# A change to a kernel

A Trainium2 kernel in raw Bass. Each change is traced through the code before it is run; then its result is given, and at the end why.

## The inputs

From the reference program:

~~~python
kernel_name = 'mk_gnn_resnorm_d4_gnn_r8_42ed6c'
~~~

The reference program's inputs, by name, type and shape:

~~~text
x: float32 [6250, 128]
src: int32 [206250]
dst: int32 [206250]
edge_attr_128: float32 [206250, 128]
L0_gnn_W: float32 [8, 128, 16]
L0_gnn_a: float32 [8, 32, 1]
L0_gnn_eb_w: float32 [8, 128]
L0_gnn_eb_b: float32 [8]
L0_gnn_eg_w: float32 [128, 128]
L0_gnn_eg_b: float32 [128]
L0_gnn_ln_g: float32 [128]
L0_gnn_ln_b: float32 [128]
L1_gnn_kernel: float32 [128, 128]
L1_gnn_kernel_attention: float32 [256, 1]
L2_gnn_global_feat: float32 [1, 128]
L2_gnn_W_c: float32 [384, 128]
L2_gnn_b_c: float32 [128]
L2_gnn_W1: float32 [128, 128]
L2_gnn_b1: float32 [128]
L2_gnn_W2: float32 [128, 128]
L2_gnn_b2: float32 [128]
L2_gnn_W3: float32 [128, 128]
L2_gnn_b3: float32 [128]
L3_gnn_W: float32 [128, 128]
L3_gnn_att: float32 [4, 64]
~~~

## The kernel

This version passes the check below. Parts that the changes do not touch are left out, as marked.

~~~python
from contextlib import ExitStack
import concourse.bass as bass
from concourse import mybir
ALU = mybir.AluOpType
ACT = mybir.ActivationFunctionType
F32 = mybir.dt.float32
I32 = mybir.dt.int32
BF16 = mybir.dt.bfloat16
AX = mybir.AxisListType
ds = bass.ds
P = 128
C = 128
# ... lines 13 to 15 left out
NBX = NB + 1
NP = NB * P
TE = -(-E // P)
G = 4
GE = TE // G
TR = -(-TE // P) * P
KR = TR // P
# ... lines 23 to 26 left out
W = 136
X8 = 8
RW = 132
KE = GE + NB - 1
# ... lines 31 to 39 left out
def stage_constants(nc, v):
    s_set, s_cp, s_io, s_pe = v.sem("c_set"), v.sem("c_cp"), v.sem("c_io"), v.sem("c_iota")
    with nc.Block() as block:
        @block.gpsimd
        def _(pool):
            nc.gpsimd.iota(v.iota_i[:, :], [[1, P]], base=0, channel_multiplier=0).then_inc(s_io, 1)
            nc.gpsimd.iota(v.part_i[:, :], [[0, 1]], base=0, channel_multiplier=1).then_inc(s_io, 1)
            nc.gpsimd.iota(v.blk_i[:, :], [[P, NBX]], base=0, channel_multiplier=0).then_inc(s_io, 1)
            nc.gpsimd.iota(v.stepn_i[:, :], [[1, 512]], base=0, channel_multiplier=0).then_inc(s_io, 1)
        @block.sync
        def _(sp):
            sp.wait_ge(s_set, 7)
            half = (TR * P - E) // 2
            for row, keys, at in ((v.src_row, v.src, 0), (v.dst_row, v.dst, 1)):
                sp.dma_start(row[:, at:at + E], keys[None, :]).then_inc(v.s_in, 16)
                for first in (E + at, E + at + half):
                    sp.dma_start(row[:, first:first + half], v.padrow[:, :]).then_inc(v.s_in, 16)
            for row in (v.dst_row, v.sorted_row):
                sp.dma_start(row[:, 0:1], v.blank[:, 0:1]).then_inc(v.s_in, 16)
                sp.dma_start(row[:, TR * P + 1:TR * P + 2], v.blank[:, 0:1]).then_inc(v.s_in, 16)
            sp.dma_start(v.X[:, 0:NB - 1, :],
                         v.x[0:(NB - 1) * P, :].rearrange("(b p) c -> p b c", p=P)).then_inc(v.s_in, 16)
            sp.dma_start(v.X[0:TAIL, NB - 1, :], v.x[(NB - 1) * P:N, :]).then_inc(v.s_in, 16)
# ... lines 63 to 67 left out
        def _(dve):
            nc.vector.memset(v.X[:, NB - 1:NBX, :], 0.0).then_inc(s_set, 1)
# ... lines 70 to 81 left out
            nc.vector.tensor_scalar(v.ident[:, :], v.iota[:, :], v.part[:, 0:1], None,
# ... lines 83 to 90 left out
def stage_weights(nc, v, name, w_dram, wt_dram, vectors, rhs):
    s_z, s_d, s_p, s_e = v.sem(name + "_z"), v.sem(name + "_d"), v.sem(name + "_p"), v.sem(name + "_e")
    with ExitStack() as mem:
        wt = mem.enter_context(nc.sbuf_tensor(name + "_wt", [P, C], F32))
        ab = mem.enter_context(nc.sbuf_tensor(name + "_ab", [P, 2 * X8], F32))
        ps = mem.enter_context(nc.psum_tensor(name + "_ps", [P, 512], F32))
        with nc.Block() as block:
            @block.vector
            def _(dve):
                nc.vector.memset(ab[:, :], 0.0).then_inc(s_z, 1)
                dve.wait_ge(s_p, 1)
                nc.vector.tensor_copy(rhs[:, C:C + 2 * X8], ps[:, 0:2 * X8]).then_inc(s_e, 1)
            @block.sync
            def _(sp):
                sp.dma_start(wt[:, :], wt_dram).then_inc(s_d, 16)
                sp.dma_start(rhs[:, 0:C], w_dram).then_inc(s_d, 16)
                sp.wait_ge(s_z, 1)
                for row, first, n, col in vectors:
                    sp.dma_start(ab[first:first + n, col:col + 1], row).then_inc(s_d, 16)
            @block.tensor
# ... lines 111 to 178 stand in the diff
    t, end = 0, max(lag + items for _, lag, items in parts)
    while t < end:
        live = [p for p in parts if t < p[1] + p[2]]
        steady = t % ring == 0 and all(t - lag >= ring for _, lag, _ in live)
        turns = (min(lag + items for _, lag, items in live) - t) // ring if steady else 0
        if turns > 1:
            with eng.Fori(0, turns) as i:
                for r in range(ring):
                    for fn, lag, _ in live:
                        at = t + r - lag
                        fn(i * ring + at, at % ring, i + at // ring)
            t += turns * ring
        else:
            for fn, lag, items in live:
                if t >= lag:
                    fn(t - lag, (t - lag) % ring, (t - lag) // ring)
            t += 1
def later(item, by=RING):
    return not isinstance(item, int) or item >= by
def chain(eng, sem):
    count = [0]
    def link(ins):
        count[0] += 1
        ins.then_inc(sem, 1)
        eng.wait_ge(sem, count[0])
# ... lines 204 to 209 stand in the diff
        sb = lambda n, s, d=F32: mem.enter_context(nc.sbuf_tensor(name + n, s, d))
        first_i, first = sb("_fi", [P, 1], I32), sb("_f", [P, 1])
        started, row = sb("_st", [P, 512]), sb("_row", [1, 2, 512])
        ps = mem.enter_context(nc.psum_tensor(name + "_ps", [P, 512], F32))
        ps2 = mem.enter_context(nc.psum_tensor(name + "_ps2", [P, 512], F32))
        with nc.Block() as block:
            @block.tensor
            def _(pe):
                nc.tensor.matmul(ps[0:NBX, 0:1], count[:, 0:NBX], v.ones[:, 0:1], start=True,
                                 stop=True).then_inc(s_pe, 1)
                pe.wait_ge(s_dve, 5)
                nc.tensor.matmul(ps2[0:1, :], v.ones[0:NBX, 0:1], started[0:NBX, :], start=True,
                                 stop=True).then_inc(s_pe, 1)
            @block.vector
            def _(dve):
# ... lines 225 to 235 left out
                link(nc.vector.tensor_scalar(row[:, 1, :], ps2[0:1, :], -1.0, None, ALU.add))
                link(nc.vector.tensor_tensor(row[:, 0, :], v.stepn[0:1, :], row[:, 1, :], ALU.subtract))
                link(nc.vector.tensor_copy(flat(steps[:, :, :]), flat(row[:, :, :])))
def stage_count_dst(nc, v, count):
    s = v.sem("cnt")
    with nc.sbuf_tensor("cnt_junk", [P, TR], F32) as junk, nc.Block() as block:
        @block.vector
        def _(dve):
            for b in range(NBX):
                if b:
                    dve.wait_ge(s, b)
                nc.vector.tensor_scalar(junk[:, :], v.dstk[:, :], float(b * P), None, ALU.is_lt, ALU.add,
                                        accum_out=count[:, b:b + 1]).then_inc(s, 1)
# ... lines 249 to 253 left out
class Blocks:
    def __init__(self, nc, eng, steps, groups, lag, ring):
        self.nc, self.eng, self.steps, self.groups, self.lag, self.ring = nc, eng, steps, groups, lag, ring
# ... lines 257 to 261 left out
    def again(self, k, u):
        if isinstance(k, int) or u + self.lag >= self.ring:
# ... lines 264 to 267 left out
def stage_expand(nc, v, name, keys, steps, n_steps, groups, width, per_edge, scatter=None, gather=None):
    s_zero, s_oh, s_t, s_oht = v.sem(name + "_z"), v.sem(name + "_oh"), v.sem(name + "_t"), v.sem(name + "_oht")
    s_got, s_add = v.sem(name + "_got"), v.sem(name + "_add")
    R = 8
    with ExitStack() as mem:
        sb = lambda n, s, d=F32: mem.enter_context(nc.sbuf_tensor(name + n, s, d))
        oh = sb("_oh", [P, R, G, P])
        oht = sb("_oht", [P, R, G * P])
        pst = [mem.enter_context(nc.psum_tensor(f"{name}_pt{u}", [P, 512], F32)) for u in range(4)]
        psx = [mem.enter_context(nc.psum_tensor(f"{name}_px{u}", [P, 512], F32)) for u in range(4)]
# ... lines 278 to 281 left out
        with nc.Block() as block:
            if scatter:
                @block.gpsimd
                def _(pool):
                    scatter.pool(pool)
                @block.sync
                def _(sp):
                    scatter.sync(sp)
            if gather:
                @block.gpsimd
                def _(pool):
                    gather.pool(pool)
                @block.sync
                def _(sp):
                    gather.sync(sp)
            @block.vector
            def _(dve):
# ... lines 299 to 301 left out
                def onehot(k, u, use):
                    g, b = blocks.load(k, u)
                    if later(k, R):
                        dve.wait_ge(s_t, k - R + 1)
# ... lines 306 to 309 left out
                def add(k, u, use):
# ... lines 311 to 317 left out
                    nc.vector.tensor_tensor(here, here, psx[u % 4][:, 0:G * X8].rearrange(
                        "p (g c) -> p g c", g=G)[:, :, 0:width], ALU.add).then_inc(s_add, 1)
                side = [(gather.scores(dve), 1, GS)] if gather else []
                pipeline(dve, n_steps, (onehot, 0), (add, 3), *side, ring=R)
            @block.tensor
            def _(pe):
                def turn(k, u, use):
                    pe.wait_ge(s_oh, k + 1)
                    if later(k, 4):
                        pe.wait_ge(s_oht, k - 3)
                    for j in range(G):
                        last = nc.tensor.transpose(pst[u % 4][:, j * P:(j + 1) * P], oh[:, u, j, :], v.ident[:, :])
                    last.then_inc(s_t, 1)
                def look(k, u, use):
# ... lines 332 to 335 left out
                    for j in range(G):
                        last = nc.tensor.matmul(psx[u % 4][:, j * X8:(j + 1) * X8], oht[:, u, j * P:(j + 1) * P],
                                                flat(v.scores[:, ds(b, 1), :]), start=True, stop=True)
                    last.then_inc(s_got, 1)
                pipeline(pe, n_steps, (turn, 0), (look, 2), ring=R)
            @block.scalar
            def _(act):
                nc.scalar.preload_act_table(ACT.Copy)
                def copy(k, u, use):
                    act.wait_ge(s_t, k + 1)
                    if later(k, R):
                        act.wait_ge(s_got, k - R + 1)
                    nc.scalar.activation(oht[:, u, :], pst[u % 4][:, :], ACT.Copy).then_inc(s_oht, 1)
                side = [(gather.index(act), 0, GS)] if gather else []
                pipeline(act, n_steps, *side, (copy, 0), ring=R)
def stage_histogram(nc, v, hist):
    s_split, s_oh, s_mm, s_end = v.sem("h_split"), v.sem("h_oh"), v.sem("h_mm"), v.sem("h_end")
    R = 4
    with ExitStack() as mem:
        sb = lambda n, s, d=F32: mem.enter_context(nc.sbuf_tensor("h" + n, s, d))
# ... lines 356 to 358 left out
        ps = mem.enter_context(nc.psum_tensor("h_ps", [P, 512], F32))
        with nc.Block() as block:
            @block.vector
            def _(dve):
# ... lines 363 to 376 left out
                pipeline(dve, GE, (onehots, 0), ring=R)
# ... lines 378 to 380 left out
            def _(pe):
# ... lines 382 to 388 left out
                pipeline(pe, GE, (count, 0), ring=R)
                nc.tensor.matmul(ps[:, 0:NBX], v.zeros[:, :], v.zeros[:, 0:NBX], start=False,
                                 stop=True).then_inc(s_end, 1)
def stage_bases(nc, v, hist, run, below):
    s, s_pe = v.sem("b_dve"), v.sem("b_pe")
    with ExitStack() as mem:
        sb = lambda n, s, d=F32: mem.enter_context(nc.sbuf_tensor("b" + n, s, d))
        h1, tot, incl, zr = sb("_h1", [P, NBX]), sb("_tot", [P, NBX]), sb("_incl", [P, NBX]), sb("_z", [P, NBX])
        ps = mem.enter_context(nc.psum_tensor("b_ps", [P, 512], F32))
        with nc.Block() as block:
# ... lines 399 to 410 left out
            def _(pe):
                pe.wait_ge(s, 2)
                nc.tensor.matmul(ps[:, 0:NBX], v.before[:, :], h1[:, :], start=True, stop=True)
                nc.tensor.matmul(ps[:, 64:64 + NBX], v.ones[:, :], h1[:, :], start=True, stop=True).then_inc(s_pe, 1)
def stage_gate_and_rank(nc, v, e_score, gated, run, posf):
    sem = v.sem
    R = 4
# ... lines 418 to 424 left out
    with ExitStack() as mem:
        sb = lambda n, s, d=F32: mem.enter_context(nc.sbuf_tensor("gr" + n, s, d))
        pb = lambda n, s, d=F32: mem.enter_context(nc.psum_tensor("gr" + n, s, d))
        H = G // 2
        wg, b1, b3 = sb("_wg", [P, W]), sb("_b1", [1, 4, H * W]), sb("_b3", [1, 3, H * W], BF16)
        bias, ones = sb("_bias", [3, H * W], BF16), sb("_ones", [3, P], BF16)
        ident = sb("_ident", [P, P], BF16)
        eT, idx, xg = sb("_eT", [P, R, G * P]), sb("_idx", [P, R, G], I32), sb("_xg", [P, R, G, W])
        gate, y, es = sb("_gate", [P, R, G, C]), sb("_y", [P, R, G, C]), sb("_es", [P, R, G, X8])
# ... lines 434 to 437 left out
        pst, psu, psq, psl = pb("_pst", [P, 512], BF16), pb("_psu", [P, 512]), pb("_psq", [P, 512]), pb("_psl", [P, 512])
# ... lines 439 to 441 left out
        with nc.Block() as block:
            @block.sync
            def _(sp):
                sp.dma_start(wg[:, 0:C], v.eg_wt).then_inc(s_w, 16)
                sp.dma_start(wg[:, C:W], v.eb_wt).then_inc(s_w, 16)
                for h in range(H):
                    sp.dma_start(b1[:, 0, h * W:h * W + C], v.eg_b).then_inc(s_w, 16)
                    sp.dma_start(b1[:, 0, h * W + C:(h + 1) * W], v.eb_b).then_inc(s_w, 16)
# ... lines 450 to 452 left out
                def load(g, u, use):
                    if later(g, R):
                        sp.wait_ge(s_gpe, g - R + 1)
                    n = E - g * G * P if isinstance(g, int) and g == GE - 1 else G * P
                    sp.dma_start(eT[:, u, 0:n], v.attr_t[:, ds(g * (G * P), n)]).then_inc(s_eT[u], 16)
                def store(g, u, use):
                    sp.wait_ge(s_y, g + 1)
                    sp.dma_start(y_out[:, ds(g * G, G), :], y[:, u, :, :]).then_inc(s_ys[u], 16)
                pipeline(sp, GE, (load, 0), (store, 3), ring=R)
                for u in range(R):
                    sp.wait_ge(s_ys[u], 16 * ((GE - u + R - 1) // R))
            @block.gpsimd
            def _(pool):
                pool.sem_inc(s_one, 1)
                def gather(g, u, use):
# ... lines 468 to 471 left out
                    for j in range(G):
                        nc.gpsimd.indirect_dma_start(
                            out=xg[:, u, j, :], out_offset=None, in_=v.table[:, :],
                            in_offset=bass.IndirectOffsetOnAxis(ap=idx[:, u, j:j + 1], axis=0)
                        ).wait_op(s_one, 1, "sem-ge").then_inc(s_xg[u], 16)
                pipeline(pool, GE, (gather, 0), ring=R)
            @block.tensor
            def _(pe):
# ... lines 480 to 482 left out
                def gates(g, u, use):
# ... lines 484 to 487 left out
                    for h in range(2):
                        nc.tensor.matmul(psg[u % 2][:, h, 0:H * W], ones[:, :], bias[:, :], start=True, stop=False)
                        for j in range(H):
                            last = nc.tensor.matmul(psg[u % 2][:, h, j * W:(j + 1) * W],
# ... lines 492 to 494 left out
                def counts(g, u, use):
# ... lines 496 to 500 left out
                    for j in range(G):
                        nc.tensor.transpose(pst[:, j * P:(j + 1) * P], ohlo[:, u, j, :], ident[:, :])
# ... lines 503 to 527 left out
                pipeline(pe, GE, (gates, 0), (lookups, 3), (same, 1), (counts, 0), ring=R)
            @block.scalar
            def _(act):
                nc.scalar.preload_act_table(ACT.Sigmoid)
                def index(g, u, use):
                    if later(g, R):
                        act.wait_ge(s_xg[u], use * (16 * G))
                    act.wait_ge(s_one, 1)
                    nc.scalar.activation(idx[:, u, :], v.srci[:, ds(g * G, G)], ACT.Copy).then_inc(s_idx, 1)
                def sigmoid(g, u, use):
                    if later(g, R):
                        act.wait_ge(s_y, g - R + 1)
                    act.wait_ge(s_gpe, g + 1)
                    nc.scalar.activation(
                        halves(gate[:, u, :, :]),
                        psg[u % 2][:, :, 0:H * W].rearrange("p b (t c) -> p b t c", t=H)[:, :, :, 0:C],
                        ACT.Sigmoid).then_inc(s_gact, 1)
                def turned(g, u, use):
                    if later(g, R):
                        act.wait_ge(s_look, g - R + 1)
                        act.wait_ge(s_q, g - R + 1)
# ... lines 549 to 555 stand in the diff
                dve.wait_ge(s_w, 16 * (2 + 2 * H))
                link = chain(dve, s_split)
                link(nc.vector.tensor_copy(b3[:, 0, :], b1[:, 0, :]))
                link(nc.vector.tensor_tensor(b1[:, 1, :], b1[:, 0, :], b3[:, 0, :], ALU.subtract))
                link(nc.vector.tensor_copy(b3[:, 1, :], b1[:, 1, :]))
                link(nc.vector.tensor_tensor(b1[:, 2, :], b1[:, 1, :], b3[:, 1, :], ALU.subtract))
                link(nc.vector.tensor_copy(b3[:, 2, :], b1[:, 2, :]))
                link(nc.vector.memset(ones[:, :], 1.0))
                link(nc.vector.tensor_copy(ident[:, :], v.ident[:, :]))
                def onehots(g, u, use):
                    if later(g, R):
                        dve.wait_ge(s_look, g - R + 1)
                        dve.wait_ge(s_mul, g - R + 1)
                    nc.vector.tensor_tensor(ohlo[:, u, :, :], v.iota[:, None, :].broadcast_to([P, G, P]),
                                            v.lo[:, ds(g * G, G), None].broadcast_to([P, G, P]),
                                            ALU.is_equal).then_inc(s_oh, 1)
# ... lines 572 to 594 left out
                def position(g, u, use):
                    dve.wait_ge(s_mul, g + 1)
                    nc.vector.tensor_reduce(posf[:, ds(g * G, G)], mul[:, u % 2, :, :], AX.X, ALU.add).then_inc(s_pos, 1)
                def gated_rows(g, u, use):
# ... lines 599 to 605 left out
                    nc.vector.tensor_tensor(
                        halves(es[:, u, :, :]),
                        psg[u % 2][:, :, 0:H * W].rearrange("p b (t c) -> p b t c", t=H)[:, :, :, C:W],
                        halves(xg[:, u, :, C:W]), ALU.add).then_inc(s_es, 1)
                def scores(g, u, use):
# ... lines 611 to 613 left out
                pipeline(dve, GE, (running, 1), (gated_rows, 1), (choose, 4), (onehots, 0), (earlier, 2),
                         (scores, 2), (position, 4), ring=R)
                dve.wait_ge(s_run, GE + 1)
                nc.vector.tensor_copy(run[:, :], cnt[:, (GE - 1) % R, G, :])
class Scatter:
    R = 4
    def __init__(self, nc, v, posi, runi, posf, run, rows_out, ranges):
# ... lines 621 to 623 left out
        self.s_sc = [v.pool_dma_sem(f"s_sc{u}") for u in range(self.R)]
        self.s_loop = v.pool_dma_sem("s_loop")
        s_pos = v.sem("s_pos")
        with nc.Block() as block:
            @block.vector
            def _(dve):
                for (first, count), to in zip(ranges, posi):
                    nc.vector.tensor_copy(to[:, :], posf[:, first * G:(first + count) * G]).then_inc(s_pos, 1)
                nc.vector.tensor_copy(self.runi[:, :], run[:, :]).then_inc(s_pos, 1)
    def buffers(self, mem):
# ... lines 634 to 638 left out
        self.name = f"sc{self.part}"
        self.part += 1
        sb = lambda n, s, d=F32: mem.enter_context(nc.sbuf_tensor(self.name + n, s, d))
# ... lines 642 to 646 left out
    def sync(self, sp):
        nc, v, R, er = self.nc, self.v, self.R, self.er
# ... lines 649 to 655 left out
        def load(n, u, use):
            g = n + self.first
            if later(n, R):
                sp.wait_ge(self.s_sc[u], self.done[u] + use * (16 * G))
            if isinstance(g, int) and g == GE - 1:
# ... lines 661 to 664 left out
        pipeline(sp, self.count, (load, 0), ring=R)
        if self.loops is not None:
            sp.wait_ge(self.s_pad, 16 * (TS - LP))
    def pool(self, pool):
        nc, v, R, er, idx = self.nc, self.v, self.R, self.er, self.idx
        posi = self.posi[self.part - 1]
        pool.sem_inc(self.s_one, 1)
# ... lines 672 to 686 left out
        def scatter(n, u, use):
            g = n + self.first
            if later(n, R):
                pool.wait_ge(self.s_sc[u], self.done[u] + use * (16 * G))
# ... lines 691 to 693 left out
            pool.wait_ge(self.s_ld[u], (use * 16 + 16) + (16 if isinstance(g, int) and g == GE - 1 else 0))
            pool.wait_ge(self.s_idx, n * 2 + 2)
            for j in range(G):
# ... lines 697 to 699 left out
                ).wait_op(self.s_one, 1, "sem-ge").then_inc(self.s_sc[u], 16)
        pipeline(pool, self.count, (scatter, 0), ring=R)
        for u in range(R):
            pool.wait_ge(self.s_sc[u], self.total(u))
# ... lines 704 to 707 left out
def stage_flags(nc, v, name, row_dram, fl):
# ... lines 709 to 711 left out
    with ExitStack() as mem:
        sb = lambda m, sh, d=I32: mem.enter_context(nc.sbuf_tensor(name + m, sh, d))
        cur, prev, nxt = sb("_c", [P, KR, P]), sb("_p", [P, KR, P]), sb("_n", [P, KR, P])
        a4 = sb("_a4", [P, 2, KR, H], F32)
        ps = [mem.enter_context(nc.psum_tensor(f"{name}_ps{d}", [P, 4, 512], F32)) for d in range(2)]
        view = lambda off: row_dram[:, off:off + n].rearrange("a (k r p) -> r (a k) p", r=P, p=P)
        with nc.Block() as block:
            @block.sync
            def _(sp):
                sp.dma_start(cur[:, :, :], view(1)).then_inc(s_ld, 16)
                sp.dma_start(prev[:, :, :], view(0)).then_inc(s_ld, 16)
                sp.dma_start(nxt[:, :, :], view(2)).then_inc(s_ld, 16)
# ... lines 724 to 742 left out
            def _(pe):
                pe.wait_ge(s, 10)
                for d in range(2):
                    for k in range(KR):
                        last = nc.tensor.transpose(ps[d][0:H, k // 4, (k % 4) * P:(k % 4 + 1) * P], a4[:, d, k, :],
                                                   v.ident[:, :])
                last.then_inc(s_pe, 1)
def stage_turn(nc, v, name, heads, source, target):
    s_t, s_c = v.sem(name + "_t"), v.sem(name + "_c")
    with ExitStack() as mem:
        ps = [mem.enter_context(nc.psum_tensor(f"{name}_ps{u}", [P, 512], F32)) for u in range(4)]
        jobs = [(h, k) for h in range(heads) for k in range(KR)]
        with nc.Block() as block:
            @block.tensor
            def _(pe):
                for n, (h, k) in enumerate(jobs):
                    if n >= 4:
                        pe.wait_ge(s_c, n - 3)
                    nc.tensor.transpose(ps[n % 4][:, 0:P], source(h, k), v.ident[:, :]).then_inc(s_t, 1)
            @block.scalar
            def _(act):
                for n, (h, k) in enumerate(jobs):
                    act.wait_ge(s_t, n + 1)
                    nc.scalar.activation(target(h, k), ps[n % 4][:, 0:P], ACT.Copy).then_inc(s_c, 1)
class Segments:
    DVE = 9
    def __init__(self, nc, v, mem, name, fl):
        self.nc, self.v, self.fl, self.heads = nc, v, fl, fl.heads
        H = fl.heads
        sb = lambda m, sh: mem.enter_context(nc.sbuf_tensor(name + m, sh, F32))
        self.V = sb("_V", [P, H, 1 + TR])
        self.before, self.behind = sb("_bef", [P, H, TR]), sb("_beh", [P, H, TR])
# ... lines 775 to 779 left out
    def psum(self, mem):
        self.ps = [mem.enter_context(self.nc.psum_tensor(f"{self.name}_psc{d}", [P, 4, 512], F32)) for d in range(2)]
# ... lines 782 to 786 left out
    def dve(self, dve, it):
        nc, fl, V = self.nc, self.fl, self.V
        at = lambda n: dve.wait_ge(self.s, it * self.DVE + n)
        rows = lambda ap: ap.rearrange("p (k c) -> p k c", c=P)
# ... lines 791 to 799 left out
        for h in range(self.heads):
            nc.vector.tensor_tensor(self.ends[:, 0, :, h], rows(self.before[:, h, :])[:, :, P - 1],
                                    rows(V[:, h, 1:1 + TR])[:, :, P - 1], ALU.max)
            last = nc.vector.tensor_copy(self.ends[:, 1, :, h], rows(self.behind[:, h, :])[:, :, 0])
# ... lines 804 to 815 left out
        for d, (g, to) in enumerate(((fl.gf, self.before), (fl.gb, self.behind))):
            for h in range(self.heads):
                for k in range(KR):
                    here = rows(to[:, h, :])[:, k, :]
# ... lines 820 to 823 left out
    def pe(self, pe, it):
        nc, v = self.nc, self.v
        pe.wait_ge(self.s, it * self.DVE + 3)
        for d in range(2):
            for k in range(KR):
                last = nc.tensor.transpose(self.ps[d][0:self.heads, k // 4, (k % 4) * P:(k % 4 + 1) * P],
                                           self.ends[:, d, k, :], v.ident[:, :])
# ... lines 831 to 833 left out
        for d in range(2):
            for k in range(KR):
                last = nc.tensor.transpose(self.ps[d][:, 0, k * H:(k + 1) * H],
                                           self.carry[d][:, d + k * P:d + (k + 1) * P], v.ident[0:H, 0:H])
# ... lines 838 to 850 left out
            def _(dve):
                seg.dve_setup(dve, s0)
                dve.wait_ge(s0, 3)
                seg.dve(dve, 0)
                nc.vector.tensor_tensor(seg.before[:, :, :], seg.before[:, :, :], seg.behind[:, :, :],
                                        ALU.max).then_inc(s1, 1)
                dve.wait_ge(s1, 1)
                nc.vector.tensor_tensor(seg.before[:, :, :], seg.V[:, :, 1:1 + TR], seg.before[:, :, :],
                                        ALU.subtract).then_inc(s1, 1)
            @block.tensor
            def _(pe):
                seg.pe(pe, 0)
            @block.scalar
            def _(act):
                act.wait_ge(s1, 2)
                nc.scalar.activation(seg.behind[:, :, :], seg.before[:, :, :], ACT.Exp).then_inc(s2, 1)
# ... lines 867 to 908 left out
            def _(pe):
                seg.pe(pe, 0)
                with pe.Fori(1, top) as it:
                    seg.pe(pe, it)
            @block.scalar
            def _(act):
                act.wait_ge(s1, 2)
                nc.scalar.activation(orig[:, :, :], orig[:, :, :], ACT.Exp).then_inc(s2, 1)
        stage_turn(nc, v, name + "t", H, lambda h, k: seg.before[:, h, k * P:(k + 1) * P],
                   lambda h, k: e[:, k * P:(k + 1) * P, first_head + h])
def stage_aggregate(nc, v, name, rows, keys, steps, n_steps, groups, weights, heads, acc, scatter=None):
    R = 8
# ... lines 921 to 923 left out
    with ExitStack() as mem:
# ... lines 925 to 928 left out
        ps = [mem.enter_context(nc.psum_tensor(f"{name}_ps{u}", [P, 512], F32)) for u in range(4)]
# ... lines 930 to 932 left out
        with nc.Block() as block:
            if scatter:
                @block.gpsimd
                def _(pool):
                    scatter.pool(pool)
                @block.sync
                def _(sp):
                    scatter.sync(sp)
# ... lines 941 to 969 left out
            def _(act):
                nc.scalar.preload_act_table(ACT.Copy)
                def load(k, u, use):
# ... lines 973 to 979 left out
                    nc.scalar.activation(wrow[:, u, :, C:width], weights[:, ds(g * G, G), 0:heads],
                                         ACT.Copy).then_inc(s_wc, 1)
# ... lines 982 to 1006 left out
def stage_update(nc, v, name, acc, heads, floor, inner):
    s, s_rt, s_sq, s_ex, s_gb = (v.sem(f"{name}_{n}") for n in ("dve", "rt", "sq", "ex", "gb"))
    with ExitStack() as mem:
# ... lines 1010 to 1014 left out
        with nc.Block() as block:
            if inner == "norm":
                @block.sync
                def _(sp):
                    sp.dma_start(gb[:, 0, :], v.ln_g.broadcast_to([P, C])).then_inc(s_gb, 16)
                    sp.dma_start(gb[:, 1, :], v.ln_b.broadcast_to([P, C])).then_inc(s_gb, 16)
            @block.vector
            def _(dve):
                link = chain(dve, s)
                def act_sqrt(x):
                    dve.sem_inc(s_rt, 1)
# ... lines 1026 to 1043 left out
                if inner == "elu":
                    link(nc.vector.tensor_scalar(T[:, :, :], Z[:, :, :], 0.0, None, ALU.min))
                    dve.sem_inc(s_ex, 1)
# ... lines 1047 to 1054 left out
            def _(act):
                if inner == "elu":
                    act.wait_ge(s_ex, 1)
                    nc.scalar.activation(T[:, :, :], T[:, :, :], ACT.Exp).then_inc(s_sq, 1)
                for n in range(1 + (inner == "norm")):
                    act.wait_ge(s_rt, n + 1)
                    nc.scalar.activation(r[:, :], r[:, :], ACT.Sqrt).then_inc(s_sq, 1)
# ... lines 1062 to 1065 left out
        def _(dve):
            nc.vector.memset(x[:, :, :], 0.0).then_inc(s, 1)
# ... lines 1068 to 1071 left out
        def _(dve):
            nc.vector.scalar_tensor_tensor(e, e, 0.2, e, ALU.mult, ALU.max).then_inc(s, 1)
def stage_clipped_attention(nc, v, keys, steps, acc):
    R = 8
    sem = v.sem
    s_z, s_idx, s_oh, s_t, s_oht, s_got = (sem("ca_" + n) for n in ("z", "idx", "oh", "t", "oht", "got"))
# ... lines 1078 to 1081 left out
    ROW = C + 1 + C
    groups = GS
    with ExitStack() as mem:
# ... lines 1085 to 1087 left out
        t = sb("_t", [P, R, 3, G])
        row = sb("_row", [P, R, G, ROW])
        pst, psx, ps = ([mem.enter_context(nc.psum_tensor(f"ca_{n}{u}", [P, 512], F32)) for u in range(2)]
                        for n in ("pt", "px", "ps"))
        src = v.sorted.rearrange("(t p) c -> p t c", p=P)
        with nc.Block() as block:
            @block.sync
            def _(sp):
                def load(k, u, use):
                    g, _ = step_of(nc, sp, steps, k, groups)
                    if later(k, R):
                        sp.wait_ge(s_mm, k - R + 1)
                    sp.dma_start(row[:, u, :, C + 1:ROW], src[:, ds(g * G, G), 0:C]).then_inc(s_at[u], 16)
                pipeline(sp, KS, (load, 0), ring=R)
            @block.gpsimd
            def _(pool):
                pool.sem_inc(s_one, 1)
# ... lines 1105 to 1115 left out
            def _(act):
                def index(k, u, use):
# ... lines 1118 to 1121 left out
                    nc.scalar.activation(idx[:, u, :], v.dsti[:, ds(g * G, G)], ACT.Copy).then_inc(s_idx, 1)
                def turned(k, u, use):
                    act.wait_ge(s_t, k + 1)
                    if later(k, R):
                        act.wait_ge(s_got, k - R + 1)
                    nc.scalar.activation(oht[:, u, :], pst[u % 2][:, :], ACT.Copy).then_inc(s_oht, 1)
                def weigh(k, u, use):
# ... lines 1129 to 1131 left out
                    nc.scalar.activation(row[:, u, :, C], t[:, u, 2, :], ACT.Exp).then_inc(s_exp, 1)
# ... lines 1133 to 1176 left out
            def _(pe):
                def turn(k, u, use):
                    pe.wait_ge(s_oh, k + 1)
                    if later(k):
                        pe.wait_ge(s_oht, k - 1)
                    for j in range(G):
                        last = nc.tensor.transpose(pst[u % 2][:, j * P:(j + 1) * P], oh[:, u, j, :], v.ident[:, :])
                    last.then_inc(s_t, 1)
# ... lines 1185 to 1203 left out
class Gather:
    R = 4
# ... lines 1206 to 1208 left out
    def buffers(self, mem):
        nc, v, R, name = self.nc, self.v, self.R, self.name
        self.s_idx, self.s_one, self.s_cp = v.sem(name + "_idx"), v.sem(name + "_one"), v.sem(name + "_cp")
        self.s_xg = [v.pool_dma_sem(f"{name}_xg{u}") for u in range(R)]
        self.s_st = [v.sem(f"{name}_st{u}") for u in range(R)]
        self.idx = mem.enter_context(nc.sbuf_tensor(name + "_idx", [P, R, G], I32))
        self.xg = mem.enter_context(nc.sbuf_tensor(name + "_xg", [P, R, G, W], F32))
    def index(self, act):
        def index(g, u, use):
# ... lines 1218 to 1221 left out
            self.nc.scalar.activation(self.idx[:, u, :], self.idx_all[:, ds(g * G, G)],
                                      ACT.Copy).then_inc(self.s_idx, 1)
        return index
    def pool(self, pool):
        nc, v, R = self.nc, self.v, self.R
        pool.sem_inc(self.s_one, 1)
        def gather(g, u, use):
            if later(g, R):
                pool.wait_ge(self.s_st[u], use * 16)
# ... lines 1231 to 1237 left out
        pipeline(pool, GS, (gather, 0), ring=R)
    def scores(self, dve):
        def scores(g, u, use):
# ... lines 1241 to 1246 left out
    def sync(self, sp):
        out = self.rows_out.rearrange("(t p) c -> p t c", p=P)
        def store(g, u, use):
            sp.wait_ge(self.s_xg[u], use * (16 * G) + 16 * G)
            sp.dma_start(out[:, ds(g * G, G), :], self.xg[:, u, :, 0:C]).then_inc(self.s_st[u], 16)
        pipeline(sp, GS, (store, 0), ring=self.R)
        for u in range(self.R):
            sp.wait_ge(self.s_st[u], 16 * ((GS - u + self.R - 1) // self.R))
def stage_sorted_keys(nc, v, taking):
    s_ld, s, s_t, s_c, s_st = (v.sem("k_" + n) for n in ("ld", "dve", "t", "c", "st"))
    with ExitStack() as mem:
        meta = mem.enter_context(nc.sbuf_tensor("k_meta", [P, TS, RW - C], F32))
        rows = mem.enter_context(nc.sbuf_tensor("k_rows", [P, KR, P], I32))
        ps = [mem.enter_context(nc.psum_tensor(f"k_ps{u}", [P, 512], F32)) for u in range(2)]
        view = v.sorted.rearrange("(t p) c -> p t c", p=P)
        with nc.Block() as block:
            @block.sync
            def _(sp):
                for n in range(KR):
                    sp.dma_start(meta[:, n * P:(n + 1) * P, :], view[:, n * P:(n + 1) * P, C:RW]).then_inc(s_ld, 16)
                sp.wait_ge(s_c, KR)
                sp.dma_start(v.sorted_row[:, 1:1 + TS * P].rearrange("a (k r p) -> r (a k) p", r=P, p=P),
                             rows[:, :, :]).then_inc(s_st, 16)
                sp.wait_ge(s_st, 16)
            @block.vector
            def _(dve):
# ... lines 1273 to 1279 left out
                for k in range(KR):
                    dve.wait_ge(s_t, k + 1)
                    nc.vector.tensor_copy(rows[:, k, :], ps[k % 2][:, 0:P]).then_inc(s_c, 1)
            @block.tensor
            def _(pe):
                pe.wait_ge(s, 1)
                for k in range(KR):
                    if k >= 2:
                        pe.wait_ge(s_c, k - 1)
                    nc.tensor.transpose(ps[k % 2][:, 0:P], v.srck[:, k * P:(k + 1) * P], v.ident[:, :]).then_inc(s_t, 1)
# ... lines 1290 to 1293 left out
        def _(dve):
            link = chain(dve, s)
            e2, o2 = flat(e[:, :, :]), flat(other[:, :, :])
            link(nc.vector.tensor_tensor(e2, e2, o2, ALU.add))
            link(nc.vector.scalar_tensor_tensor(e2, e2, 0.2, e2, ALU.mult, ALU.max))
def stage_mlp(nc, v, aggr):
    NX = NBX * P
# ... lines 1301 to 1304 left out
    with ExitStack() as mem:
        sb = lambda n, sh, d=F32: mem.enter_context(nc.sbuf_tensor("m" + n, sh, d))
        wt = {n: sb("_" + n, [P, C]) for n in names}
        gf, bc, b1, b2, b3 = sb("_gf", [P, 1]), sb("_bc", [P, 1]), sb("_b1", [P, 1]), sb("_b2", [P, 1]), sb("_b3", [1, C])
        xt, at, cc = sb("_xt", [P, NX]), sb("_at", [P, NX]), sb("_cc", [P, 1])
# ... lines 1310 to 1312 left out
            def _(sp):
                for n, src in (("wx", v.Wc[0:C, :]), ("wa", v.Wc[C:2 * C, :]), ("wg", v.Wc[2 * C:3 * C, :]),
                               ("m1", v.M1), ("m2", v.M2), ("m3", v.M3)):
                    sp.dma_start(wt[n][:, :], src).then_inc(s_w, 16)
                for t, src in ((gf, v.gf), (bc, v.bc), (b1, v.m1b), (b2, v.m2b), (b3, v.m3b)):
                    sp.dma_start(t[:, :], src).then_inc(s_w, 16)
            @block.tensor
            def _(pe):
                pe.wait_ge(s_w, 16 * 11)
                nc.tensor.matmul(psg[:, 0:1], wt["wg"][:, :], gf[:, :], start=True, stop=True).then_inc(s_z, 1)
            @block.vector
            def _(dve):
                dve.wait_ge(s_z, 1)
                nc.vector.tensor_tensor(cc[:, :], psg[:, 0:1], bc[:, :], ALU.add).then_inc(s_z, 1)
        def transposed(name, source, target):
            s_x, s_t, s_c = v.sem(name + "_x"), v.sem(name + "_t"), v.sem(name + "_c")
            with ExitStack() as m2:
                xs = m2.enter_context(nc.sbuf_tensor(name + "_xs", [P, RING, C], F32))
                ps = [m2.enter_context(nc.psum_tensor(f"{name}_ps{u}", [P, 512], F32)) for u in range(RING)]
                with nc.Block() as block:
                    @block.vector
                    def _(dve):
                        def stage(b, u, use):
                            if later(b):
                                dve.wait_ge(s_t, b - 1)
                            nc.vector.tensor_scalar(xs[:, u, :], flat(source[:, ds(b, 1), 0:C]), 0.0, None,
                                                    ALU.add).then_inc(s_x, 1)
                        def put(b, u, use):
                            dve.wait_ge(s_t, b + 1)
                            nc.vector.tensor_scalar(target[:, ds(b * P, P)], ps[u][:, 0:P], 0.0, None,
                                                    ALU.add).then_inc(s_c, 1)
                        pipeline(dve, NBX, (stage, 0), (put, 1))
                    @block.tensor
                    def _(pe):
                        def turn(b, u, use):
                            pe.wait_ge(s_x, b + 1)
                            if later(b):
                                pe.wait_ge(s_c, b - 1)
                            nc.tensor.transpose(ps[u][:, 0:P], xs[:, u, :], v.ident[:, :]).then_inc(s_t, 1)
                        pipeline(pe, NBX, (turn, 0))
        def layer(name, terms, bias, out):
            s_mm, s_o = v.sem(name + "_mm"), v.sem(name + "_o")
            with ExitStack() as m2:
                ps = [m2.enter_context(nc.psum_tensor(f"{name}_ps{u}", [P, 512], F32)) for u in range(RING)]
# ... lines 1357 to 1368 left out
                    def _(dve):
                        def add(c, u, use):
                            dve.wait_ge(s_mm, c + 1)
                            nc.vector.tensor_scalar(out[:, ds(c * CH, CH)], ps[u][:, 0:CH], bias[:, 0:1], None,
                                                    ALU.add).then_inc(s_o, 1)
                        pipeline(dve, NCH, (add, 0))
# ... lines 1375 to 1378 left out
                def _(dve):
                    link = chain(dve, s)
                    link(nc.vector.scalar_tensor_tensor(t[:, :], z[:, :], -1.0, z[:, :], ALU.mult, ALU.min))
                    link(nc.vector.tensor_scalar(z[:, :], z[:, :], 0.0, None, ALU.max))
                    dve.wait_ge(s2, 2)
                    link(nc.vector.tensor_tensor(z[:, :], z[:, :], t[:, :], ALU.add))
                @block.scalar
                def _(act):
                    act.wait_ge(s, 1)
                    nc.scalar.activation(t[:, :], t[:, :], ACT.Exp).then_inc(s2, 1)
                    act.wait_ge(s2, 1)
                    nc.scalar.activation(t[:, :], t[:, :], ACT.Ln, bias=1.0).then_inc(s2, 1)
# ... lines 1391 to 1397 left out
        s_x, s_mm, s_o = v.sem("mo_x"), v.sem("mo_mm"), v.sem("mo_o")
        xs = sb("_xs", [P, RING, P])
        ps = [mem.enter_context(nc.psum_tensor(f"mo_ps{u}", [P, 512], F32)) for u in range(RING)]
        with nc.Block() as block:
            @block.vector
            def _(dve):
                def stage(b, u, use):
                    if later(b):
                        dve.wait_ge(s_mm, b - 1)
                    nc.vector.tensor_scalar(xs[:, u, :], xt[:, ds(b * P, P)], 0.0, None, ALU.add).then_inc(s_x, 1)
                def put(b, u, use):
                    dve.wait_ge(s_mm, b + 1)
                    nc.vector.tensor_scalar(flat(aggr[:, ds(b, 1), 0:C]), ps[u][:, 0:C], 0.0, None,
                                            ALU.add).then_inc(s_o, 1)
                pipeline(dve, NBX, (stage, 0), (put, 1))
            @block.tensor
            def _(pe):
                def mm(b, u, use):
                    pe.wait_ge(s_x, b + 1)
                    if later(b):
                        pe.wait_ge(s_o, b - 1)
                    nc.tensor.matmul(ps[u][:, 0:C], v.ones[0:1, :], b3[:, :], start=True, stop=False)
                    nc.tensor.matmul(ps[u][:, 0:C], xs[:, u, :], wt["m3"][:, :], start=False,
                                     stop=True).then_inc(s_mm, 1)
                pipeline(pe, NBX, (mm, 0))
# ... lines 1423 to 1425 left out
        def _(pool):
            for s in v.layer_sems:
                pool.sem_clear(s)
# ... lines 1429 to 1438 left out
def build(nc, v):
    with ExitStack() as ctx:
        def sb(name, shape, dt=F32, mem=ctx):
            return mem.enter_context(nc.sbuf_tensor(name, shape, dt))
        v.layer_sems = []
        v.sem = lambda name: v.layer_sems.append(nc.alloc_semaphore(name=name)) or v.layer_sems[-1]
# ... lines 1445 to 1448 left out
        v.X = sb("X", [P, NBX, C])
# ... lines 1450 to 1453 left out
        v.ident, v.before, v.after = sb("ident", [P, P]), sb("before", [P, P]), sb("after", [P, P])
        v.ones, v.zeros = sb("ones", [P, P]), sb("zeros", [P, P])
        v.scores = sb("scores", [P, NBX, X8])
# ... lines 1457 to 1459 left out
        v.table = dram("table", (NBX * P, W))
# ... lines 1461 to 1548 left out
        with nc.Block() as block:
            @block.sync
            def _(sp):
                sp.dma_start(v.out[0:(NB - 1) * P, :].rearrange("(b p) c -> p b c", p=P),
                             v.X[:, 0:NB - 1, :]).then_inc(s_out, 16)
                sp.dma_start(v.out[(NB - 1) * P:N, :], v.X[0:TAIL, NB - 1, :]).then_inc(s_out, 16)
                sp.wait_ge(s_out, 32)
def dump(nc, v, acc, steps):
    s_dbg = v.sem("dbg")
    with nc.Block() as block:
        @block.sync
        def _(sp):
            sp.dma_start(v.out[:, :], v.table[0:N, 0:C]).then_inc(s_dbg, 16)
            sp.dma_start(v.dbg0[:, :], acc[:, :, :].rearrange("p b c -> p (b c)")).then_inc(s_dbg, 16)
            sp.dma_start(v.dbg2[:, :], v.X[:, :, :].rearrange("p b c -> p (b c)")).then_inc(s_dbg, 16)
            sp.wait_ge(s_dbg, 48)
# ... lines 1565 to 1597 left out
~~~

## The check

Each version is built for the chip and then run in the instruction-level simulator with its race detector on. The run must end, and the outputs must be finite and agree with the reference within bounds. A version can fail by a data race, a semaphore race, a deadlock, NaN or inf, wrong values, a read of memory that it has not written, or a refusal by the build. The simulator fills memory that was never written with NaN and refuses most reads of bytes that still belong to an earlier tile.

## Change 1, to the kernel above

~~~diff
--- before.py
+++ after.py
@@ -111,68 +111,6 @@
             def _(pe):
                 pe.wait_ge(s_d, 16 * (2 + len(vectors)))
                 nc.tensor.matmul(ps[:, 0:2 * X8], wt[:, :], ab[:, :], start=True, stop=True).then_inc(s_p, 1)
-def stage_node_table(nc, v, name, rhs, table, scores):
-    s_x, s_xf = v.sem(name + "_x"), v.sem(name + "_xf")
-    s_t, s_xt, s_h = v.sem(name + "_t"), v.sem(name + "_xt"), v.sem(name + "_h")
-    s_row, s_sc = v.sem(name + "_row"), v.sem(name + "_sc")
-    s_st = [v.sem(f"{name}_st{u}") for u in range(2)]
-    with ExitStack() as mem:
-        xs = mem.enter_context(nc.sbuf_tensor(name + "_xs", [P, 2, C], F32))
-        xt = mem.enter_context(nc.sbuf_tensor(name + "_xt", [P, 2, P], F32))
-        row = mem.enter_context(nc.sbuf_tensor(name + "_row", [P, 2, W], F32))
-        pst = [mem.enter_context(nc.psum_tensor(f"{name}_pst{u}", [P, 512], F32)) for u in range(2)]
-        psh = [mem.enter_context(nc.psum_tensor(f"{name}_psh{u}", [P, 512], F32)) for u in range(2)]
-        out = table.rearrange("(b p) w -> p b w", p=P)
-        with nc.Block() as block:
-            @block.vector
-            def _(dve):
-                dve.sem_inc(s_xf, 2)
-                with dve.Fori(0, NBX // 2) as i:
-                    for u in range(2):
-                        b = i * 2 + u
-                        dve.wait_ge(s_xf, b + 1)
-                        nc.vector.tensor_scalar(xs[:, u, :], v.X[:, ds(b, 1), :].rearrange("p a c -> p (a c)"),
-                                                0.0, None, ALU.add).then_inc(s_x, 1)
-                    for u in range(2):
-                        b = i * 2 + u
-                        dve.wait_ge(s_h, b + 1)
-                        dve.wait_ge(s_st[u], i * 16 + 16)
-                        nc.vector.tensor_copy(row[:, u, :], psh[u][:, 0:W]).then_inc(s_row, 1)
-                        nc.vector.tensor_scalar(scores[:, ds(b, 1), :].rearrange("p a c -> p (a c)"),
-                                                psh[u][:, W:W + X8], 0.0, None, ALU.add).then_inc(s_sc, 1)
-            @block.tensor
-            def _(pe):
-                with pe.Fori(0, NBX // 2) as i:
-                    for u in range(2):
-                        b = i * 2 + u
-                        pe.wait_ge(s_x, b + 1)
-                        nc.tensor.transpose(pst[u][:, 0:P], xs[:, u, :], v.ident[:, :]).then_inc(s_xf, 1)
-                    for u in range(2):
-                        b = i * 2 + u
-                        pe.wait_ge(s_xt, b + 1)
-                        pe.wait_ge(s_sc, b + 1)
-                        nc.tensor.matmul(psh[u][:, 0:W + X8], xt[:, u, :], rhs[:, :], start=True,
-                                         stop=True).then_inc(s_h, 1)
-            @block.scalar
-            def _(act):
-                act.sem_inc(s_sc, 2)
-                with act.Fori(0, NBX // 2) as i:
-                    for u in range(2):
-                        b = i * 2 + u
-                        act.wait_ge(s_xf, b + 3)
-                        act.wait_ge(s_sc, b + 1)
-                        nc.scalar.activation(xt[:, u, :], pst[u][:, 0:P], ACT.Copy).then_inc(s_xt, 1)
-            @block.sync
-            def _(sp):
-                for u in range(2):
-                    sp.sem_inc(s_st[u], 16)
-                with sp.Fori(0, NBX // 2) as i:
-                    for u in range(2):
-                        b = i * 2 + u
-                        sp.wait_ge(s_row, b + 1)
-                        sp.dma_start(out[:, ds(b, 1), :], row[:, u:u + 1, :]).then_inc(s_st[u], 16)
-                for u in range(2):
-                    sp.wait_ge(s_st[u], 16 + 16 * (NBX // 2))
 RING = 2
 def pipeline(eng, n, *parts, ring=RING):
     parts = [(p[0], p[1], p[2] if len(p) > 2 else n) for p in parts]
@@ -204,6 +142,67 @@
     return link
 def flat(ap):
     return ap.rearrange("p a c -> p (a c)")
+def stage_node_table(nc, v, name, rhs, table, scores):
+    R = 4
+    s_x, s_t, s_xt, s_h, s_row, s_sc = (v.sem(f"{name}_{n}") for n in ("x", "t", "xt", "h", "row", "sc"))
+    s_st = [v.sem(f"{name}_st{u}") for u in range(R)]
+    with ExitStack() as mem:
+        xs = mem.enter_context(nc.sbuf_tensor(name + "_xs", [P, R, C], F32))
+        xt = mem.enter_context(nc.sbuf_tensor(name + "_xt", [P, R, P], F32))
+        row = mem.enter_context(nc.sbuf_tensor(name + "_row", [P, R, W], F32))
+        pst = [mem.enter_context(nc.psum_tensor(f"{name}_pst{u}", [P, 512], F32)) for u in range(R)]
+        psh = [mem.enter_context(nc.psum_tensor(f"{name}_psh{u}", [P, 512], F32)) for u in range(R)]
+        out = table.rearrange("(b p) w -> p b w", p=P)
+        with nc.Block() as block:
+            @block.vector
+            def _(dve):
+                def stage(b, u, use):
+                    if later(b, R):
+                        dve.wait_ge(s_t, b - R + 1)
+                    nc.vector.tensor_scalar(xs[:, u, :], flat(v.X[:, ds(b, 1), :]), 0.0, None,
+                                            ALU.add).then_inc(s_x, 1)
+                def put(b, u, use):
+                    dve.wait_ge(s_h, b + 1)
+                    nc.vector.tensor_scalar(flat(scores[:, ds(b, 1), :]), psh[u][:, W:W + X8], 0.0, None,
+                                            ALU.add).then_inc(s_sc, 1)
+                pipeline(dve, NBX, (stage, 0), (put, 2), ring=R)
+            @block.tensor
+            def _(pe):
+                def turn(b, u, use):
+                    if later(b, R):
+                        pe.wait_ge(s_xt, b - R + 1)
+                    pe.wait_ge(s_x, b + 1)
+                    nc.tensor.transpose(pst[u][:, 0:P], xs[:, u, :], v.ident[:, :]).then_inc(s_t, 1)
+                def product(b, u, use):
+                    if later(b, R):
+                        pe.wait_ge(s_sc, b - R + 1)
+                        pe.wait_ge(s_row, b - R + 1)
+                    pe.wait_ge(s_xt, b + 1)
+                    nc.tensor.matmul(psh[u][:, 0:W + X8], xt[:, u, :], rhs[:, :], start=True,
+                                     stop=True).then_inc(s_h, 1)
+                pipeline(pe, NBX, (turn, 0), (product, 1), ring=R)
+            @block.scalar
+            def _(act):
+                nc.scalar.preload_act_table(ACT.Copy)
+                def copy(b, u, use):
+                    if later(b, R):
+                        act.wait_ge(s_h, b - R + 1)
+                    act.wait_ge(s_t, b + 1)
+                    nc.scalar.activation(xt[:, u, :], pst[u][:, 0:P], ACT.Copy).then_inc(s_xt, 1)
+                def rows(b, u, use):
+                    if later(b, R):
+                        act.wait_ge(s_st[u], use * 16)
+                    act.wait_ge(s_h, b + 1)
+                    nc.scalar.activation(row[:, u, :], psh[u][:, 0:W], ACT.Copy).then_inc(s_row, 1)
+                pipeline(act, NBX, (copy, 0), (rows, 2), ring=R)
+            @block.sync
+            def _(sp):
+                def store(b, u, use):
+                    sp.wait_ge(s_row, b + 1)
+                    sp.dma_start(out[:, ds(b, 1), :], row[:, u:u + 1, :]).then_inc(s_st[u], 16)
+                pipeline(sp, NBX, (store, 0), ring=R)
+                for u in range(R):
+                    sp.wait_ge(s_st[u], 16 * ((NBX - u + R - 1) // R))
 def stage_steps(nc, v, name, count, groups, steps):
     s_dve, s_pe = v.sem(name + "_dve"), v.sem(name + "_pe")
     with ExitStack() as mem:
@@ -549,7 +548,7 @@
                     act.wait_ge(s_cnt, g + 1)
                     nc.scalar.activation(ohtb[:, u, :], pst[:, :], ACT.Copy).then_inc(s_ohtb, 1)
                     nc.scalar.activation(oht[:, u, :], pst[:, :], ACT.Copy).then_inc(s_oht, 1)
-                pipeline(act, GE, (index, 0), (turned, 0), (sigmoid, 0), ring=R)
+                pipeline(act, GE, (index, 0), (turned, 2), (sigmoid, 2), ring=R)
             @block.vector
             def _(dve):
                 nc.vector.tensor_copy(cnt[:, R - 1, G, :], run[:, :]).then_inc(s_run, 1)
~~~

### Trace

1. The diff, hunk by hunk.
   - Hunk 1 removes the old `stage_node_table`: two slots, 2 + 2 PSUM banks, preset credits (`s_xf` +2, `s_sc` +2, `s_st[u]` +16).
   - Hunk 2 adds a new `stage_node_table` built on `pipeline` with `R = 4`: `xs`, `xt`, `row` of four slots, `pst` ×4, `psh` ×4, semaphores x, t, xt, h, row, sc and four `s_st`. ScalarE now does the `row` copy, and VectorE keeps the `scores` copy.
   - Hunk 3 changes ScalarE in the gate stage from lags (0, 0, 0) to `(index, 0), (turned, 2), (sigmoid, 2)`.

2. Space and names. PSUM is 8 tensors of 512 fp32, which is 8 × 2 KiB = 16 KiB, all eight banks. `stage_expand` in the passing kernel also opens four `pst` and four `psx` at 2 KiB each, so eight banks are free when a stage of this kind starts. SBUF grows by 2 × (512 + 512 + 544) = 3136 bytes per partition, which is small. Semaphores go from 9 to 10 a call. `pipeline`, `later` and `flat` are module names resolved at call time, and `flat` now precedes the function anyway.

3. Removed credits. Does any new wait still count on them? `turn` waits `s_xt >= b - 3` only from b = 4. `product` waits `s_sc` and `s_row >= b - 3` from b = 4. `rows` waits `s_st[u] >= use * 16`, so b = 4 has use = 1 and needs 16, the store of block 0; b = 9 has u = 1, use = 2 and needs 32, blocks 1 and 5. The final wait is `16 * ((NBX - u + R - 1) // R)`, the number of blocks with b % 4 = u, without a credit. The counts agree.

4. Loop form of `pipeline`. With lags 0 and 2, t = 4 is not steady because 4 - 2 < 4. At t = 8 it is. Lag 2 gives `at = 6 + r`, so r = 0 calls `fn(i*4 + 6, 2, i + 1)` and r = 2 calls `fn(i*4 + 8, 0, i + 2)`. Slot and use match b % 4 and b // 4. Register items have b ≥ 4, so `later` returning True is right. The tail is unrolled with integers, and NBX need not be a multiple of 4.

5. Reuse of each slot.
   - `xs[u]` is written by `stage(b)` after `s_t >= b - 3`, so transpose b - 4 has read it.
   - `pst[u]` is written after `s_xt >= b - 3`, so copy b - 4 has read it.
   - `xt[u]` is written after `s_h >= b - 3`, so matmul b - 4 is complete.
   - `psh[u]` is written after both `s_sc` and `s_row` reach b - 3, so both readers of block b - 4 are done.
   - `row[u]` is written after the DMA of block b - 4 has its full 16.
   Each counter has one incrementing engine, and the increments sit on the producing instructions. For `s_st[u]`, store b + 4 needs `rows(b + 4)`, which waited for store b, so no two DMAs of one slot are in flight together.

6. Deadlock in the table stage? At trip t the tensor queue does turn(t), product(t-1); ScalarE does copy(t), rows(t-2); VectorE does stage(t), put(t-2). For t = 5: turn(5) needs copy(1) and stage(5); product(4) needs put(0), rows(0), copy(4). VectorE issues put(0) at its trip 2 and ScalarE rows(0) at its trip 2, both needing only product(0), issued at tensor trip 1. copy(5) needs turn(5) and product(1). stage(5) needs turn(1). Every requirement belongs to an earlier position, so there is no cycle. In the tail, product(NBX-1) needs copy(NBX-1), and rows(NBX-1) follows it.

7. Two readers of one bank. `put(b)` reads `psh[u][:, W:W + X8]` on VectorE, and `rows(b)` reads `psh[u][:, 0:W]` on ScalarE. Both wait only for `s_h >= b + 1`, and nothing orders them against each other. Does that count as a fault? The Trainium skill's PSUM page says that ScalarE and VectorE reads of one bank and quadrant collide on silicon, reads against reads included, even at disjoint columns. So on the chip this pair is a real hazard. In the simulated check, neither access writes, their columns are disjoint (0–135 and 136–143), and the values do not depend on order. A detector of unordered conflicting accesses needs a write in the pair; whether this one also models read against read is not settled by the printed lines. This stays open as the main risk.

8. Operands. `activation` with `ACT.Copy` from PSUM fp32 to SBUF fp32 is legal, and so is `tensor_scalar` with one PSUM input. The matmul output is 144 columns, below 512. `row` is fully written, all 136 columns, before its DMA. `rhs` columns 0 to 143 are filled by `stage_weights`: C plus 2 × 8.

9. Gate stage. The order on ScalarE becomes index(g+2), turned(g), sigmoid(g); only `index` moves earlier. Overwrite of `idx[:, u, :]`: index(g) waits `s_xg[u] >= use * (16 * G)`, so gather g - 4 has landed in full. For g = 4 that is 64, four DMAs of 16. Gather g in turn follows index(g), whose wait has already been met, so counts of two uses do not mix. This is independent of the lag.

10. Can the earlier index block ScalarE for ever? index(g+2) needs gather(g-2), which needs index(g-2), already issued, and a free `xg` slot, last used by block g - 6. The release of block g - 6 uses sigmoid(g-6), issued four trips before. The waits of lines 468 to 471 are left out, but any release by block g - 6 refers to work older than turned(g). turned and sigmoid keep their mutual order, so the tensor and vector chains see the same sequence. For GE trips, `turned` and `sigmoid` finish two trips after `index`, by the `live` filter.

11. Weighing. Slot reuse, counts, the tail and the moved lag all close. The riskiest new access is the ScalarE read of `psh` beside the VectorE read; against the later matmul it is closed by `pe.wait_ge(s_row, b - R + 1)`, next to the `s_sc` wait. Against the other reader nothing closes it, so a bank conflict report is the leading way to fail. Since both are reads with fixed data, a pass is forecast with that reserve.

Verdict before the run: it passes the check (chance of passing: 66 in 100).

### Result

The version failed with a data race.

~~~text
PsumBankConflict: PSUM bank conflict (core 0): Activation READ(t0_psh0) and the earlier DVE READ(t0_psh0) both use PSUM bank 4, partitions 0-31, and nothing orders them: the earlier instruction is DVE instruction #22 and engine Activation is only synchronized with DVE instructions through #21.
Prior Instruction I-162 : DVE TensorScalarPtr wait:S[t0_h]>=1 out=[dt.float32@scores_set:[[400, 128], [1, 8]]] in=[dt.float32@t0_psh0_set+136:[[512, 128], [1, 8]], 0] op0=AluOpType.add reverse0=False op1=AluOpType.bypass reverse1=False apply_transpose=False is_tensor_scalar_addr=False is_scalar_tensor_tensor=False is_tensor_tensor_scan=False negate_second_output=False  update:S[t0_sc]++1
Current Instruction I-406 : ACT Activation wait:S[t0_h]>=1 out=[dt.float32@t0_row_set:[[544, 128], [1, 136]]] in=[dt.float32@t0_psh0_set:[[512, 128], [1, 136]], 0, 1, 0] func=ActivationFunctionType.Copy  update:S[t0_row]++1
~~~

## Trying a fix

Step 7 found it: `t0_psh0` in bank 4 is read by `put` (VectorE, `#22`) and `rows` (Activation, synchronized only through `#21`), both merely at `S[t0_h]>=1`. The repair can order this pair per block; `rows` can wait on the existing `s_sc`.

~~~diff
--- before.py
+++ after.py
@@ -194,4 +194,5 @@
                         act.wait_ge(s_st[u], use * 16)
                     act.wait_ge(s_h, b + 1)
+                    act.wait_ge(s_sc, b + 1)
                     nc.scalar.activation(row[:, u, :], psh[u][:, 0:W], ACT.Copy).then_inc(s_row, 1)
                 pipeline(act, NBX, (copy, 0), (rows, 2), ring=R)
~~~

`rows(b)` now follows `put(b)`, and the next writer of the bank still waits for both. `put(b)` needs only `product(b)` and, ahead of it, `stage(b + 2)`, which needs `turn(b - 2)`; none needs `rows(b)`, so no cycle arises. `s_sc` rises once per block on one engine, so the count is exact. The main remaining risk is a fault in the gate stage's moved lags, where some waits are left out. Chance of passing: 86 in 100.

The patched version passed the check.

The pass confirms that one wait in `rows` orders the two readers of each `psh[u]`; the patched version was not run on a chip. The patch cures the fault and keeps the change whole. It gives up the overlap of `put(b)` and `rows(b)`, which the bank does not allow. `act.wait_ge(s_h, b + 1)` is now implied by the new wait, as is `product`'s `s_sc` wait by its `s_row` wait. The gate-stage lags were not tested alone.

## Why change 1 failed

The deciding rule is on the Trainium skill's PSUM page: two engines on one bank and quadrant must be kept apart, reads included, even at disjoint columns. Before the change `tensor_copy` and `tensor_scalar` both read `psh[u]` from VectorE's one queue, so no two engines read it. By that page, reads that overlap on a chip mostly return wrong data, and the run completes with status 1004, though near the edge of the overlap the data can be wrong without that error (this version was not run on a chip).

The trace in hindsight. Step 7 found the exact pair and the page's rule and left the risk open, but played it down for the check with "A detector of unordered conflicting accesses needs a write in the pair". That was assumed; the check does report a read against a read.

Step 11 followed the same assumption. It named the conflict as the leading risk with nothing to close it, yet forecast a pass because both accesses are "reads with fixed data". Fixed data do not help when a colliding read returns wrong values.

Step 10 also miscounts. `index(g+2)` is issued at trip g + 2 and `sigmoid(g-6)` at trip g - 4, which is six trips before, not four. The deadlock argument there does not depend on it.

To carry over. When a change puts two accesses to one PSUM bank and quadrant on different engines, check that a wait, or a chain of waits, orders them. Being reads, or at disjoint columns, does not excuse them.
